# A change to a kernel

A Trainium2 kernel in raw Bass. Each change is traced through the code before it is run; then its result is given, and at the end why.

## The inputs

The reference program's inputs, by name, type and shape:

~~~text
x: float32 [16, 128, 256]
ctx_1024: float32 [16, 128, 256]
g_xattn: float32 [1]
g_ffn: float32 [1]
L0_xattn_ln_g: float32 [256]
L0_xattn_ln_b: float32 [256]
L0_xattn_cln_g: float32 [256]
L0_xattn_cln_b: float32 [256]
L0_xattn_Wq: float32 [256, 1024]
L0_xattn_Wkv: float32 [256, 128]
L0_xattn_Wo: float32 [1024, 256]
L0_xattn_Wff1: float32 [256, 2048]
L0_xattn_Wff2: float32 [1024, 256]
L0_ffn_gate_w: float32 [8, 256]
L0_ffn_up_w: float32 [8, 256, 256]
L0_ffn_up_b: float32 [8, 256]
L0_ffn_down_w: float32 [8, 256, 256]
L0_ffn_down_b: float32 [8, 256]
L0_ffn_sh_up_w: float32 [256, 256]
L0_ffn_sh_up_b: float32 [256]
L0_ffn_sh_down_w: float32 [256, 256]
L0_ffn_sh_down_b: float32 [256]
~~~

## The kernel

This version passes the check below. Parts that the changes do not touch are left out, as marked.

~~~python
from contextlib import ExitStack
import numpy as np
import concourse.bass as bass
from concourse import mybir
F32 = mybir.dt.float32
F32R = mybir.dt.float32r
I32 = mybir.dt.int32
ALU = mybir.AluOpType
ACT = mybir.ActivationFunctionType
AX = mybir.AxisListType
P = 128
NB, D = 16, 256
H, DH = 16, 64
FF = 1024
NE, HID = 8, 256
KT = D // P
NG = NB // 2
GT = 2 * P
NU = 8
# ... lines 20 to 31 left out
def mix_index(name, g, first, last):
    if g is None:
        return MIX_PRO.index(name)
    if first:
        return len(MIX_PRO) + MIX_FIRST.index(name)
    base = len(MIX_PRO) + len(MIX_FIRST) - len(MIX_MID)
    return g * len(MIX_MID) + (base + (MIX_LAST if last else MIX_MID).index(name))
# ... lines 39 to 44 left out
CHUNKS_A = ["wkv", "wq0", "wq1", "ff1_0", "ff2_0", "wo_0", "ff1_1", "ff1_2", "ff2_1", "wo_1", "ff1_3"]
# ... lines 46 to 49 left out
NCA = len(CHUNKS_A)
NPOS = NE + 1
# ... lines 52 to 54 left out
NTS = NB - 2
NCH = 2 * NTS
TILES = NCH + NE - 1
WINDOW = 4
NWIN = (TILES + 1) // WINDOW
# ... lines 60 to 68 left out
def program(nc, x, ctx_in, g_xattn, g_ffn, ln_g, ln_b, cln_g, cln_b, Wq, Wkv, Wo, Wff1, Wff2,
            gate_w, up_w, up_b, down_w, down_b, sh_up_w, sh_up_b, sh_down_w, sh_down_b, out):
    stack = ExitStack()
    with stack:
# ... lines 73 to 87 left out
        ident = sb("ident", [P, P])
# ... lines 89 to 137 left out
        shared_brow, brow = acts[:, 0:D], acts[:, D:D + 2 * NE * D]
        ones, before = vv[0][:, 0, :], vv[0][:, 1, :]
# ... lines 140 to 151 left out
        pack = spare[0:1, 940:940 + NWIN]
        rows_g = spare[:, 0:4 * D].rearrange("p (s n) -> p s n", s=4)
        xg = kz
# ... lines 155 to 160 left out
        norm_rows = nc.dram_tensor("norm_rows", (NTS * P, D), F32).ap()
        slot_rows = nc.dram_tensor("slot_rows", (TILES * P, D), F32).ap()
# ... lines 163 to 169 stand in the diff
        x_in = [sem(f"x_in{g}") for g in range(NG)]
        ctx_loaded = sem("ctx_loaded")
# ... lines 172 to 174 left out
        chunk_split_done = [sem(f"chunk_split_done{n}") for n in range(NCA)]
        ring_hi_done = sem("ring_hi_done")
        ring_ready = sem("ring_ready")
# ... lines 178 to 184 left out
        mix_filled = sem("mix_filled")
# ... lines 186 to 198 left out
        exp_done = sem("exp_done")
# ... lines 200 to 203 left out
        pT_ready = sem("pT_ready")
        pv_filled = sem("pv_filled")
        oh_done = sem("oh_done")
        o_ready = sem("o_ready")
        wo_done = sem("wo_done")
# ... lines 209 to 212 left out
        ff2_done = sem("ff2_done")
        x1_done = sem("x1_done")
# ... lines 215 to 222 left out
        shared_zeroed = sem("shared_zeroed")
        shared_brow_in = sem("shared_brow_in")
        brow_zeroed = sem("brow_zeroed")
# ... lines 226 to 234 left out
        gathered = [sem(f"gathered{i}") for i in range(4)]
        gT_filled = sem("gT_filled")
        xgh_done = sem("xgh_done")
        xg_ready = sem("xg_ready")
        tile_up_filled = sem("tile_up_filled")
# ... lines 240 to 256 left out
        def buffer(n):
            if n < NCA:
                i = n % NSTAGE
                return (stage[:, i, :] if i < 2 else spare[:, (i - 2) * 1024:(i - 1) * 1024]), i
            i = (n - NCA) % 4
# ... lines 262 to 273 stand in the diff
        def back(n):
            if n < 24:
                return xmT_t[:, n // 6, (n % 6) * D:(n % 6 + 1) * D].bitcast(F32)
            return rows_g[:, n - 24, :]
        def chunk_split(n):
            c, (src, _) = CHUNKS_A[n], buffer(n)
            i = int(c[-1])
            if c.startswith("wq"):
                return src, wq[0][:, i, :], wq[1][:, i, :]
            if c.startswith("ff1"):
                w = [t.rearrange("p k (h n) -> p (k h) n", h=2)[:, :, 256 * i:256 * i + 256] for t in wf1]
                return src.rearrange("p (k n) -> p k n", k=4), w[0], w[1]
            w = [t[:, 4 * i:4 * i + 4, :] for t in (wf2 if c.startswith("ff2") else wo)]
            return src.rearrange("p (k n) -> p k n", k=4), w[0], w[1]
        def expert_split(c):
            dst = shared if c == 0 else experts[:, (c - 1) * 2048:c * 2048].rearrange("p (m k n) -> p m k n", m=4, k=KT)
            return buffer(NCA + c)[0].rearrange("p (m k n) -> p m k n", m=2, k=KT), dst
        def chunk_loads(n):
# ... lines 292 to 303 left out
            if name.startswith("ff1"):
                src = Wff1.rearrange("(k p) (h n) -> p k h n", p=P, h=2)[:, :, :, 256 * i:256 * i + 256]
                dst = s.rearrange("p (k h n) -> p k h n", k=KT, h=2)
# ... lines 307 to 311 left out
        def landed(eng, n):
            eng.wait_ge(stage_full[buffer(n)[1]], stage_value(n))
        def split(eng, n):
            eng.wait_ge(chunk_split_done[n] if n < NCA else ring_ready, 1 if n < NCA else n - NCA + 1)
        def halves(bank_ap, two):
            return bank_ap[:, :].rearrange("p (a n) -> p a n", a=two)
        @block.sync
        def _(sp):
# ... lines 320 to 327 left out
            def load_chunk(n):
# ... lines 329 to 332 left out
                for dst, src in chunk_loads(n):
                    sp.dma_start(dst, src).then_inc(stage_full[buf], 16)
# ... lines 335 to 357 left out
            sp.wait_ge(shared_zeroed, 1)
# ... lines 359 to 361 left out
            sp.wait_ge(pT_filled, NG * NU)
# ... lines 363 to 366 left out
            sp.wait_ge(brow_zeroed, 1)
# ... lines 368 to 383 left out
        def _(pool):
            pool.memset(ident[:, :], 0.0).then_inc(ident_done, 1)
            pool.wait_ge(ident_done, 1)
            pool.affine_select(out=ident[:, :], in_=ident[:, :], compare_op=ALU.not_equal, fill=1.0, base=0,
                               pattern=[[-1, P]], channel_multiplier=1).then_inc(ident_done, 1)
            pool.dma_start(dbrow[0:1, :], sh_down_b.rearrange("(a n) -> a n", a=1)).then_inc(dbrow_in, 16)
            pool.dma_start(dbrow[1:NPOS, :], down_b).then_inc(dbrow_in, 16)
# ... lines 391 to 393 left out
            def split_lo(n):
                src, hi, lo = chunk_split(n)
                pool.wait_ge(chunk_hi_done, n)
                pool.tensor_tensor(lo, src, hi.bitcast(F32), ALU.subtract).then_inc(chunk_split_done[n], 1)
            def transposed_lo(dst, count, ready):
# ... lines 399 to 404 stand in the diff
                    pool.wait_ge(rden_done, u + 1)
                    pool.tensor_tensor(pr[:, s % 2], pr[:, s % 2],
                                       rden[:, s % 2, :].unsqueeze(2).broadcast_to((P, 4, P)),
                                       ALU.mult).then_inc(probs_ready, 1)
                    pool.wait_ge(uh_done, u + 1)
                    pool.tensor_tensor(uT[1][:, s % 2, :], uf[:, :], uT[0][:, s % 2, :].bitcast(F32),
# ... lines 411 to 416 stand in the diff
                if not last:
                    transposed_lo(xnT, g * 2 + 4, xnT_ready)
# ... lines 419 to 422 left out
            with pool.Fori(1, NG - 1) as g:
                iteration(g)
            iteration(NG - 1, last=True)
            pool.wait_ge(xnT_ready, NG)
            pool.iota(iota_lo, [[1, P]], base=0, channel_multiplier=0, allow_small_or_imprecise_dtypes=True)
# ... lines 428 to 459 stand in the diff
                if t >= 4:
                    pool.wait_ge(gT_filled, t - 3)
                pool.indirect_dma_start(rows_g[:, t % 4, :], None, norm_rows[:, :],
                                        bass.IndirectOffsetOnAxis(ap=slot_token[:, t:t + 1], axis=0)
                                        ).then_inc(gathered[t % 4], 16)
            pool.wait_ge(gT_filled, TILES)
            for i in range(4):
                pool.wait_ge(y_stored[i], 16 * len(range(i, TILES, 4)))
# ... lines 468 to 475 left out
        def _(act):
# ... lines 477 to 485 left out
            def transposed_hi(name, g, first, last, dst):
                act.wait_ge(mix_freed, mix_index(name, g, first, last) + 1)
                act.activation(dst[:, :, :], tf[:, :, :], ACT.Copy).then_inc(tfh_done, 1)
            def keys_values_hi(g, first, last):
                b = mix_ps[mix_bank("K", g, first, last)]
                act.wait_ge(mix_filled, mix_index("K", g, first, last) + 1)
# ... lines 492 to 497 left out
                act.wait_ge(mix_filled, mix_index("V", g, first, last) + 1)
                act.activation(vv[0][:, :, :], halves(b, 2)[:, :, 0:P], ACT.Copy).then_inc(vh_done, 1)
            def queries_hi(pair, g, first, last):
                b = mix_ps[mix_bank(f"QP{pair}", g, first, last)]
                act.wait_ge(mix_filled, mix_index(f"QP{pair}", g, first, last) + 1)
                act.activation(q[0][:, 2 * pair:2 * pair + 2, :], halves(b, 2), ACT.Copy).then_inc(qh_done, 1)
            def attended_hi(u, very_first):
                act.wait_ge(pv_filled, u + 1)
                if not very_first:
                    act.wait_ge(wo_done, u)
# ... lines 508 to 512 left out
            def probs_hi(u, very_first):
                act.wait_ge(pT_filled, u + 1)
                if not very_first:
                    act.wait_ge(pv_filled, u)
                act.activation(pT[0][:, :], t_ps[:, :], ACT.Copy).then_inc(pTh_done, 1)
            def iteration(g, first=False, last=False):
                for s in range(NU + 2):
# ... lines 520 to 522 left out
                    if 1 <= s <= NU:
                        act.wait_ge(mix_freed, mix_index(f"FF{s - 1}", g, first, last) + 1)
                        if not (first and s < 3):
                            act.wait_ge(ff2_done, u - 2)
                        act.activation(uT[0][:, (s - 1) % 2, :], uf[:, :], ACT.Copy).then_inc(uh_done, 1)
                    if s < NU:
# ... lines 529 to 534 left out
                        done.then_inc(exp_done, 1)
# ... lines 536 to 542 left out
                    if 1 <= s <= NU:
                        probs_hi(u - 1, first and s == 1)
                    if s < NU:
                        b = mix_ps[mix_bank(f"FF{s}", g, first, last)]
                        act.wait_ge(mix_filled, mix_index(f"FF{s}", g, first, last) + 1)
# ... lines 548 to 553 stand in the diff
                        transposed_hi("TXx", g, first, last, xnT[0])
                        keys_values_hi(g, first, last)
# ... lines 556 to 561 stand in the diff
                act.activation(hi, src, ACT.Copy).then_inc(chunk_hi_done, 1)
            split_hi(1)
            split_hi(2)
# ... lines 565 to 571 left out
            with act.Fori(1, NG - 1) as g:
                iteration(g)
            iteration(NG - 1, last=True)
            def up_bias(pos):
                act.activation(bias[:, :, :], cols[:, :, bass.ds(pos + 4, 1)], ACT.Copy).then_inc(bias_done, 1)
            def hidden_hi(step, parity, pos, n):
                act.wait_ge(bias_done, pos + 1)
                for m in range(KT):
                    act.wait_ge(up_filled, step * KT + (m + 1))
                    if not (isinstance(step, int) and step == 0):
                        act.wait_ge(h_ready, step * KT + (m - KT + 1))
                    act.activation(hf[:, m, 0:n], up_ps[2 * parity + m][:, 0:n], ACT.Silu,
                                   bias=bias[:, m, :]).then_inc(silu_done, 1)
                    act.wait_ge(silu_done, step * KT + (m + 1))
                    if m == 0:
                        if isinstance(step, int):
                            if step >= 2:
                                act.wait_ge(dn_filled, USE_DOWN[step - 2] + 2 if step < 6 else USE_DENSE + step - 5)
                        else:
                            act.wait_ge(dn_filled, step + (USE_DENSE - 5))
# ... lines 592 to 627 stand in the diff
                if runs(t - 1):
                    act.wait_ge(hT_filled, t)
                    if not (isinstance(t, int) and t < 3):
                        act.wait_ge(tile_down_filled, t - 2)
                    act.activation(hsT[0][(c + 1) % 2][:, :, :], halves(bank[4 + (c + 1) % 2], 4)[:, 0:2, :], ACT.Copy
# ... lines 633 to 639 left out
            with act.Fori(0, NE // 2 - 1) as i:
# ... lines 641 to 644 left out
        def _(dve):
# ... lines 646 to 694 left out
            def transposed(name, g, first, last, gn):
# ... lines 696 to 699 left out
                dve.wait_ge(mix_filled, n + 1)
# ... lines 701 to 721 left out
            def queries_lo(pair, g, first, last, gn):
                b = mix_ps[mix_bank(f"QP{pair}", g, first, last)]
                dve.wait_ge(qh_done, gn * 4 + (pair + 1))
                dve.tensor_tensor(q[1][:, 2 * pair:2 * pair + 2, :], halves(b, 2),
                                  q[0][:, 2 * pair:2 * pair + 2, :].bitcast(F32), ALU.subtract).then_inc(mix_freed, 1)
            def early_lo(n):
                src, hi, lo = chunk_split(n)
                dve.wait_ge(chunk_hi_done, n)
                dve.tensor_tensor(lo, src, hi.bitcast(F32), ALU.subtract).then_inc(chunk_split_done[n], 1)
# ... lines 731 to 775 left out
            def attended_lo(u):
# ... lines 777 to 781 left out
                done.then_inc(o_ready, 1)
            def x1_split(g, b):
                at = bass.ds(g * GT, GT)
                dve.tensor_scalar(xmT[0][:, :, at], halves(b, KT), 1.0, None, ALU.mult).then_inc(xmh_done, 1)
                dve.wait_ge(xmh_done, g + 1)
                return dve.tensor_tensor(xmT[1][:, :, at], halves(b, KT), xmT[0][:, :, at].bitcast(F32), ALU.subtract)
            def iteration(g, first=False, last=False):
# ... lines 789 to 797 left out
                for s in range(NU + 2):
                    u = g * NU + s
                    if s < NU:
                        dve.wait_ge(scores_filled, u + 1)
                        if not (first and s < 2):
                            dve.wait_ge(exp_done, u - 1)
# ... lines 804 to 809 left out
                    if s == 0 and not first:
                        dve.wait_ge(x1_done, g)
# ... lines 812 to 821 left out
                    if s == 5 and not first:
                        dve.wait_ge(mix_filled, mix_index("X1T", g, first, last) + 1)
# ... lines 824 to 826 left out
                    if s == 7 and not first:
                        b = mix_ps[mix_bank("GL", g, first, last)]
                        dve.wait_ge(mix_filled, mix_index("GL", g, first, last) + 1)
                        dve.tensor_copy(lgT[:, bass.ds(g * GT - GT, GT)], b[0:NE, 0:GT]).then_inc(mix_freed, 1)
                    if s < NU:
                        dve.wait_ge(exp_done, u + 1)
# ... lines 833 to 836 left out
                    if 1 <= s <= NU:
                        dve.wait_ge(pTh_done, u)
                        dve.tensor_tensor(pT[1][:, :], t_ps[:, :], pT[0][:, :].bitcast(F32), ALU.subtract
                                          ).then_inc(pT_ready, 1)
                    small_step()
                    if s < NU:
# ... lines 843 to 849 left out
                        dve.scalar_tensor_tensor(uf[:, :], b[:, 0:GT], 0.5, u1[:, :], ALU.mult, ALU.mult
# ... lines 851 to 860 left out
                    if s == NU and not last:
                        transposed("TXx", g, first, last, g + 1)
                        keys_values_lo(g, first, last, g + 1)
# ... lines 864 to 869 stand in the diff
                                         ).then_inc(x1_done, 1)
            dve.wait_ge(gates_done, 1)
            iteration(0, first=True)
            for g in range(2, NG):
                dve.wait_ge(x_in[g], 16)
            with dve.Fori(1, NG - 1) as g:
                iteration(g)
            iteration(NG - 1, last=True)
# ... lines 878 to 883 left out
            def hidden_lo(step, parity, n):
                for m in range(KT):
                    dve.wait_ge(hh_done, step * KT + (m + 1))
                    dve.tensor_tensor(hh[:, parity, 1, m, 0:n], hf[:, m, 0:n], hh[:, parity, 0, m, 0:n].bitcast(F32),
                                      ALU.subtract).then_inc(h_ready, 1)
# ... lines 889 to 898 left out
            def add_shared(j):
                for half in range(2):
                    add_tiles(USE_DOWN[j] + half, USE_DOWN[j] + half, TPS * j + 2 * half, 0)
            def add_dense(e, parity):
                add_tiles(e + USE_DENSE, USE_DENSE + parity, NTS, e + 1)
            def gate_logits(t0, t1, b, count, filled, copied):
# ... lines 905 to 909 left out
                dve.tensor_tensor(gb[:, T, :], lg[:, T, :], per_tile(g1, t0, t1), ALU.subtract).then_inc(shifted_done, 1)
# ... lines 911 to 924 left out
            def gate_second(t0, t1):
                T = slice(t0, t1)
                link(dve.scalar_tensor_tensor(lg[:, T, :], oh1[:, T, :], -2.0, ga[:, T, :], ALU.mult, ALU.add))
                link(dve.tensor_reduce(g2[:, T], lg[:, T, :], AX.X, ALU.max))
                link(dve.tensor_tensor(gb[:, T, :], lg[:, T, :], per_tile(g2, t0, t1), ALU.is_equal))
                link(dve.tensor_tensor(gb[:, T, :], gb[:, T, :], rio[:, T, :], ALU.mult))
                link(dve.tensor_reduce(g3[:, T], gb[:, T, :], AX.X, ALU.max))
                link(dve.tensor_tensor(lg[:, T, :], rio[:, T, :], per_tile(g3, t0, t1), ALU.is_equal))
            def gate_weights(t0, t1):
                T = slice(t0, t1)
                link(dve.scalar_tensor_tensor(g3[:, T], g1[:, T], 1e-20, g2[:, T], ALU.add, ALU.add))
                link(dve.reciprocal(g3[:, T], g3[:, T]))
                link(dve.tensor_scalar(g3[:, T], g3[:, T], gates[:, 1:2], None, ALU.mult))
                dve.tensor_tensor(g1[:, T], g1[:, T], g3[:, T], ALU.mult)
                link(dve.tensor_tensor(g2[:, T], g2[:, T], g3[:, T], ALU.mult))
# ... lines 940 to 945 stand in the diff
                              lg[:, 0:NTS, :], ALU.add).then_inc(chosen_done, 1)
# ... lines 947 to 957 stand in the diff
            a8, b8, c8 = small[:, 0:NE], small[:, NE:2 * NE], small[:, 2 * NE:3 * NE]
            link(dve.tensor_scalar(a8.bitcast(I32), pos[:, NTS, :], P - 1.0, None, ALU.add))
# ... lines 960 to 967 left out
            link(dve.tensor_tensor(other, ends, c8, ALU.subtract))
            dve.scalar_tensor_tensor(rank[:, :, :], other.unsqueeze(1).broadcast_to((P, NTS, NE)), float(P),
                                     pos[:, 0:NTS, :], ALU.mult, ALU.add).then_inc(dn_freed, 1)
            dve.wait_ge(dn_freed, USE_RANK + 1)
            dve.tensor_tensor(slots8[:, 0:NTS, :], rank[:, :, :], oh1[:, 0:NTS, :], ALU.mult)
            link(dve.tensor_tensor(slots8[:, NTS:NCH, :], rank[:, :, :], lg[:, 0:NTS, :], ALU.mult))
# ... lines 974 to 980 left out
            def hots(w):
# ... lines 982 to 984 left out
                dve.tensor_tensor(hi_hot[w], eq, token.unsqueeze(2).broadcast_to((P, WAVE, TCOLS)), ALU.mult)
                dve.tensor_tensor(lo_hot, flo[:, w * WAVE:(w + 1) * WAVE].unsqueeze(2).broadcast_to((P, WAVE, P)),
                                  iota_lo.unsqueeze(1).broadcast_to((P, WAVE, P)), ALU.is_equal).then_inc(hot_done, 1)
            hots(0)
            hidden_lo(2, 0, ST)
# ... lines 990 to 997 stand in the diff
            link(dve.tensor_scalar(tile_expert, tile_expert, NE - 1.0, None, ALU.min))
            by_window = tile_expert.rearrange("p (w k) -> p w k", k=WINDOW)
            link(dve.tensor_copy(pack, by_window[:, 0:NWIN, 0]))
            for k in range(1, WINDOW + 2):
# ... lines 1002 to 1009 stand in the diff
            dve.wait_ge(bias_stored, 16 * 6)
            x1_split(NG - 1, dn_ps[USE_X1T % 4]).then_inc(dn_freed, 1)
            def last_gate(t):
                if t == 1:
                    dve.wait_ge(last_logits_filled, 1)
                    dve.tensor_copy(last_lgT, bank[6][0:NE, D:2 * D]).then_inc(last_logits_copied, 1)
                if t == 2:
                    gate_logits(NTS, NB, bank[7][:, D:], 2, (last_logits_filled, 2), (last_logits_copied, 2))
# ... lines 1018 to 1021 left out
                if t == 5:
                    gate_weights(NTS, NB)
                    dve.tensor_tensor(oh1[:, NTS:NB, :], oh1[:, NTS:NB, :], per_tile(g1, NTS, NB), ALU.mult)
                    link(dve.tensor_tensor(lg[:, NTS:NB, :], lg[:, NTS:NB, :], per_tile(g2, NTS, NB), ALU.mult))
# ... lines 1026 to 1035 stand in the diff
                                      hsT[0][(c + 1) % 2][:, :, :].bitcast(F32), ALU.subtract).then_inc(hT_ready, 1)
                if runs(t - 2):
                    dve.wait_ge(tile_down_filled, t - 1)
                    b = (c + 2) % 4
                    if isinstance(t, int):
                        if t >= 6:
                            dve.wait_ge(y_stored[b], 16 * ((t - 2) // 4))
                    else:
                        i, j = loop
                        dve.wait_ge(y_stored[b], i * 16)
                    dve.tensor_copy(ys[:, b, :], bank[6 + c % 2][:, 0:D]).then_inc(y_copied, 1)
                if loop is None:
# ... lines 1048 to 1052 left out
            def add_back(t, i=None):
                n = 2 * t
                for c in range(2):
                    if i is None:
                        dve.wait_ge(back_in[t % 3], 32 * (t // 3 + 1))
                        at, src, w = xs[:, t, :], back(n + c), (g1, g2)[c][:, t:t + 1]
                        dve.wait_ge(back_added, n + c) if n + c else None
                    else:
                        dve.wait_ge(back_in[t], i * 32 + 32)
                        at = xs[:, bass.ds(i * 3 + t, 1), :].rearrange("p a n -> p (a n)")
                        src = xmT_t[:, bass.ds(i, 1), (n + c) * D:(n + c + 1) * D].rearrange("p a n -> p (a n)").bitcast(F32)
                        w = (g1, g2)[c][:, bass.ds(i * 3 + t, 1)]
                        if n + c:
                            dve.wait_ge(back_added, i * 6 + (n + c))
                    dve.scalar_tensor_tensor(at, src, w, at, ALU.mult, ALU.add).then_inc(back_added, 1)
            hidden_lo(STEPS + 1, 1, GT)
            add_dense(0, 0)
            with dve.Fori(0, NE // 2 - 1) as i:
# ... lines 1071 to 1078 stand in the diff
        @block.tensor
        def _(pe):
            def matmul3(ps, wts, mov, first, last):
# ... lines 1082 to 1084 left out
            def mix(name, g, first, last):
                n = mix_index(name, g, first, last)
                if not (isinstance(n, int) and n < 3):
                    pe.wait_ge(mix_freed, n - 2)
                return mix_ps[mix_bank(name, g, first, last)]
            def transposes(b, tiles):
                for i in range(2):
                    for k in range(KT):
                        done = pe.transpose(b[:, k * GT + i * P:k * GT + (i + 1) * P], tiles[:, i, k * P:(k + 1) * P],
                                            ident[:, :])
                return done
            def norm_T(name, g, first, last, gn):
# ... lines 1097 to 1099 left out
                transposes(b, xn[:, 0:2] if isx else xn[:, 2:4]).then_inc(mix_filled, 1)
            def keys(g, first, last, gn):
# ... lines 1102 to 1105 left out
                done.then_inc(mix_filled, 1)
            def values(g, first, last, gn):
                b = mix("V", g, first, last)
                for i in range(2):
                    for k in range(KT):
                        done = matmul3(b[:, i * GT:(i + 1) * GT], [t[:, k, i * P:(i + 1) * P] for t in cnT],
                                       [w[:, k, :].unsqueeze(1).broadcast_to((P, 2, P)) for w in wv],
                                       k == 0, k == KT - 1)
                done.then_inc(mix_filled, 1)
            def queries(pair, g, first, last, gn):
                b = mix(f"QP{pair}", g, first, last)
                pe.wait_ge(xnT_ready, gn + 1)
                for i in range(2):
                    m = 2 * pair + i
                    for k in range(KT):
                        done = matmul3(b[:, i * GT:(i + 1) * GT], [w[:, k, m * P:(m + 1) * P] for w in wq],
                                       [t[:, k, :] for t in xnT], k == 0, k == KT - 1)
                done.then_inc(mix_filled, 1)
# ... lines 1124 to 1128 left out
            def attend(u, s, very_first):
                pe.wait_ge(pT_ready, u + 1)
                if not very_first:
                    pe.wait_ge(o_ready, u)
                matmul3(pv_ps[:, :], [t[:, s % 2, :] for t in vv], [t[:, :] for t in pT], True, True
                        ).then_inc(pv_filled, 1)
            def project(u, s, last_of_group):
                pe.wait_ge(o_ready, u + 1)
                b = s % 2
                for m in range(2):
                    done = matmul3(out_ps[:, b * D:(b + 1) * D], [t[:, m, :] for t in oT],
                                   [w[:, 2 * (s // 2) + m, :] for w in wo], False, last_of_group)
                done.then_inc(wo_done, 1)
            def iteration(g, first=False, last=False):
# ... lines 1143 to 1145 left out
                for s in range(NU + 2):
                    u = g * NU + s
                    if s < NU:
                        if not (first and s < 2):
                            pe.wait_ge(exp_done, u - 1)
# ... lines 1151 to 1154 left out
                        if s in (4, 6):
                            pe.wait_ge(mix_freed, mix_index(f"QP{s // 2}", g, first, last) + 1)
# ... lines 1157 to 1168 left out
                    if s == 5 and not first:
                        b = mix("X1T", g, first, last)
                        pe.wait_ge(x1norm_done, g)
                        transposes(b, xn[:, 0:2]).then_inc(mix_filled, 1)
                    if s == 6 and not last:
                        norm_T("TXc", g, first, last, g + 1)
                    if s == 7 and not first:
                        b = mix("GL", g, first, last)
                        pe.wait_ge(gw_done, 2)
                        pe.wait_ge(mix_freed, mix_index("X1T", g, first, last) + 1)
                        logits(b, g - 1).then_inc(mix_filled, 1)
                    if s < NU:
# ... lines 1181 to 1187 left out
                        done.then_inc(mix_filled, 1)
                    if s == NU and not last:
                        norm_T("TXx", g, first, last, g + 1)
                    if 1 <= s <= NU:
                        pe.wait_ge(probs_ready, u)
                        if not (first and s == 1):
                            pe.wait_ge(pT_ready, u - 1)
                        for h in range(4):
                            done = pe.transpose(t_ps[:, h * P:(h + 1) * P], pr[:, (s - 1) % 2, h, :], ident[:, :])
                        done.then_inc(pT_filled, 1)
                    if 2 <= s <= NU:
                        chunk([5, 9][(s - 2) // 4])
                        project(u - 2, s - 2, False)
                    if 1 <= s <= NU:
                        pe.wait_ge(u_ready, u)
                        chunk([4, 8][(s - 1) // 4])
                        if s == 1 and not first:
                            pe.wait_ge(x1_done, g)
# ... lines 1206 to 1208 left out
                                           [w[:, s - 1, :] for w in wf2], s == 1 and b == 0, False)
                        done.then_inc(ff2_done, 1)
# ... lines 1211 to 1220 stand in the diff
            for k in range(KT):
                done = pe.transpose(bank[0][:, k * NROW:(k + 1) * NROW], rows[:, k * P:(k + 1) * P],
                                    ident[0:NROW, 0:NROW])
# ... lines 1224 to 1229 left out
            values(None, False, False, 0)
            split(pe, 1)
            split(pe, 2)
            queries(0, None, False, False, 0)
            queries(1, None, False, False, 0)
            iteration(0, first=True)
            with pe.Fori(1, NG - 1) as g:
# ... lines 1237 to 1266 left out
            def expert_w(e):
                def w(m, k, at, n):
                    first = e * 2048 + ((m * KT + k) * HID + at)
                    return experts[:, first:first + n] if isinstance(e, int) else experts[:, bass.ds(first, n)]
# ... lines 1271 to 1277 left out
            def dense_up(e, parity):
                up(e + STEPS, parity, expert_w(e), NTS * P, GT)
# ... lines 1280 to 1301 stand in the diff
            pe.matmul(b[:, 0:n], before, chosen, start=True, stop=False, skip_group_check=True)
            for d in range(1, NTS + 1):
# ... lines 1304 to 1314 left out
            ids = bank[3]
# ... lines 1316 to 1320 left out
            pe.wait_ge(x1norm_done, NG)
            transposes(b, ct[:, :, :]).then_inc(dn_filled, 1)
            for n in range(NE):
                split(pe, NCA + 1 + n)
            pe.wait_ge(brow_in, 32)
            pe.wait_ge(sorted_done, 1)
            pe.wait_ge(dn_freed, USE_X1T + 1)
# ... lines 1328 to 1346 stand in the diff
                    b = bank[2 + c % 2][:, 0:HID]
                    pe.wait_ge(xg_ready, t + 1)
                    add_bias(b, e * D)
                    for kt in range(KT):
# ... lines 1351 to 1356 stand in the diff
                    for kt in range(KT):
                        done = pe.transpose(b[:, kt * P:(kt + 1) * P], hs[:, (c + 1) % 2, kt * P:(kt + 1) * P], ident[:, :])
                    done.then_inc(hT_filled, 1)
                if loop is None and t == 0:
                    logits(bank[6][:, D:], NG - 1).then_inc(last_logits_filled, 1)
                if loop is None and t == 1:
                    pe.wait_ge(last_logits_copied, 1)
                    for i in range(2):
                        done = pe.transpose(bank[7][:, D + i * NE:D + (i + 1) * NE], last_lgT[:, i * P:(i + 1) * P],
                                            ident[0:NE, 0:NE])
                    done.then_inc(last_logits_filled, 1)
                if runs(t - 2):
                    e = (experts_of >> (SHIFT * k)) & (NE - 1)
                    b = bank[6 + c % 2][:, 0:D]
# ... lines 1371 to 1383 left out
            pe.wait_ge(y_copied, TILES)
# ... lines 1385 to 1408 left out
~~~

## The check

Each version is built for the chip and then run in the instruction-level simulator with its race detector on. The run must end, and the outputs must be finite and agree with the reference within bounds. A version can fail by a data race, a semaphore race, a deadlock, NaN or inf, wrong values, a read of memory that it has not written, or a refusal by the build. The simulator fills memory that was never written with NaN and refuses most reads of bytes that still belong to an earlier tile.

## Change 1, to the kernel above

~~~diff
--- before.py
+++ after.py
@@ -163,7 +163,7 @@
         bias_rows = nc.dram_tensor("bias_rows", (2, 2 * NE + 1, D), F32).ap()
         bank = [stack.enter_context(nc.psum_tensor(f"bank{i}", [P, 512], F32)) for i in range(8)]
         sc_ps, t_ps, pv_ps, out_ps, mix_ps = bank[0:2], bank[2], bank[3], bank[4], bank[5:8]
-        up_ps, dn_ps = bank[0:4], bank[4:8]
+        up_ps, dn_ps = bank[0:4], [*bank[5:8], bank[4]]
         rows_in = sem("rows_in")
         gates_loaded = sem("gates_loaded")
         dbrow_in = sem("dbrow_in")
@@ -262,12 +262,12 @@
             return (stage[:, i, :] if i < 2 else pr.rearrange("p s h n -> p (s h n)") if i == 2
                     else spare[:, 1024:2048]), i
         def tile_loop(eng, step):
-            for t in range(-1, WINDOW + 2):
+            for t in range(-2, WINDOW + 2):
                 step(t, t % 4, None)
-            with eng.Fori(1, (TILES - 3) // WINDOW) as i:
+            with eng.Fori(1, (TILES - 3) // WINDOW - 1) as i:
                 for j in range(WINDOW):
                     step(i * WINDOW + (2 + j), (2 + j) % 4, (i, j))
-            for t in range(TILES - 1, TILES + 2):
+            for t in range(TILES - 1 - WINDOW, TILES + 2):
                 step(t, t % 4, None)
         def runs(t):
             return not isinstance(t, int) or 0 <= t < TILES
@@ -399,6 +399,12 @@
                 pool.wait_ge(tfh_done, count)
                 pool.tensor_tensor(dst[1][:, :, :], tf[:, :, :], dst[0][:, :, :].bitcast(F32), ALU.subtract
                                    ).then_inc(ready, 1)
+            def expert_lo(c):
+                src, dst = expert_split(c)
+                pool.wait_ge(ring_hi_done, c + 1)
+                for m in range(2):
+                    done = pool.tensor_tensor(dst[:, 2 * m + 1], src[:, m], dst[:, 2 * m].bitcast(F32), ALU.subtract)
+                done.then_inc(ring_ready, 1)
             def iteration(g, first=False, last=False):
                 for s in range(NU):
                     u = g * NU + s
@@ -411,6 +417,10 @@
                                        ALU.subtract).then_inc(u_ready, 1)
                     if s == 6 and not last:
                         transposed_lo(cnT, g * 2 + 3, cnT_ready)
+                    if s == 4 and last:
+                        pool.memset(shared_brow.bitcast(F32), 0.0).then_inc(shared_zeroed, 1)
+                    if s == 6 and last:
+                        expert_lo(0)
                     if first:
                         for n in CHUNK_SLOT.get(s, []):
                             split_lo(n)
@@ -428,32 +438,19 @@
             pool.iota(iota_tile, [[1, 40]], base=0, channel_multiplier=0, allow_small_or_imprecise_dtypes=True)
             pool.iota(token, [[P, NTS]], base=0, channel_multiplier=1, allow_small_or_imprecise_dtypes=True
                       ).then_inc(sort_consts, 1)
-            def split_expert(c):
-                src, dst = expert_split(c)
-                landed(pool, NCA + c)
-                if c < 2:
-                    for m in range(2):
-                        done = pool.tensor_scalar(dst[:, 2 * m], src[:, m], 1.0, None, ALU.mult)
-                    done.then_inc(ring_hi_done, 1)
-                pool.wait_ge(ring_hi_done, c + 1)
-                for m in range(2):
-                    done = pool.tensor_tensor(dst[:, 2 * m + 1], src[:, m], dst[:, 2 * m].bitcast(F32), ALU.subtract)
-                done.then_inc(ring_ready, 1)
-            pool.wait_ge(mix_filled, mix_index("QP3", NG - 1, False, True) + 1)
-            pool.memset(shared_brow.bitcast(F32), 0.0).then_inc(shared_zeroed, 1)
-            split_expert(0)
-            pool.wait_ge(mix_filled, mix_index("FF7", NG - 1, False, True) + 1)
-            split_expert(1)
-            pool.wait_ge(ff2_done, NG * NU)
-            pool.wait_ge(wo_done, NG * NU)
+            pool.wait_ge(pv_filled, NG * NU)
             pool.memset(ones.bitcast(F32), 1.0)
-            pool.memset(brow.bitcast(F32), 0.0).then_inc(brow_zeroed, 1)
             pool.memset(before.bitcast(F32), 1.0).then_inc(sort_consts, 1)
             pool.wait_ge(sort_consts, 2)
             pool.affine_select(out=before, in_=before.bitcast(F32), compare_op=ALU.is_gt, fill=0.0,
                                base=0, pattern=[[1, P]], channel_multiplier=-1).then_inc(sort_consts, 1)
-            for c in range(2, NPOS):
-                split_expert(c)
+            for c in range(1, 5):
+                expert_lo(c)
+            pool.wait_ge(ff2_done, NG * NU)
+            pool.wait_ge(wo_done, NG * NU)
+            pool.memset(brow.bitcast(F32), 0.0).then_inc(brow_zeroed, 1)
+            for c in range(5, NPOS):
+                expert_lo(c)
             pool.wait_ge(rows_stored, 16 * (NG - 1))
             pool.wait_ge(sorted_done, 1)
             for t in range(TILES):
@@ -548,6 +545,8 @@
                         if not (first and s == 0):
                             act.wait_ge(u1_done, u)
                         act.activation(th[:, :], b[:, GT:2 * GT], ACT.Tanh, scale=0.5).then_inc(tanh_done, 1)
+                    if s == 5 and last:
+                        expert_hi(0)
                     if s == 6 and not last:
                         transposed_hi("TXc", g, first, last, cnT[0])
                     if s == NU and not last:
@@ -556,6 +555,10 @@
                 if not last:
                     queries_hi(0, g, first, last)
                     queries_hi(1, g, first, last)
+            def expert_hi(c):
+                src, dst = expert_split(c)
+                landed(act, NCA + c)
+                act.activation(dst[:, 0::2], src, ACT.Copy).then_inc(ring_hi_done, 1)
             def split_hi(n):
                 src, hi, _ = chunk_split(n)
                 landed(act, n)
@@ -592,36 +595,30 @@
                     act.activation(hh[:, parity, 0, m, 0:n], hf[:, m, 0:n], ACT.Copy).then_inc(hh_done, 1)
             act.wait_ge(cols_done, 1)
             up_bias(0)
+            expert_hi(1)
+            expert_hi(2)
             act.wait_ge(shifted_done, 1)
             act.activation(ga[:, 0:NTS, :], gb[:, 0:NTS, :], ACT.Exp).then_inc(gexp_done, 1)
+            expert_hi(3)
             act.wait_ge(rows_stored, 16 * (NG - 1))
-            def expert_hi(c):
-                src, dst = expert_split(c)
-                landed(act, NCA + c)
-                act.activation(dst[:, 0::2], src, ACT.Copy).then_inc(ring_hi_done, 1)
             hidden_hi(0, 0, 0, ST)
             act.wait_ge(wo_done, NG * NU)
-            act.wait_ge(ring_hi_done, 2)
-            expert_hi(2)
-            expert_hi(3)
+            for c in (4, 5):
+                expert_hi(c)
             hidden_hi(1, 1, 0, ST)
-            for c in (4, 5, 6):
+            for c in (6, 7):
                 expert_hi(c)
             hidden_hi(2, 0, 0, ST)
-            for c in (7, 8):
-                expert_hi(c)
+            expert_hi(8)
             def tile_step(t, c, loop):
-                if runs(t + 1):
-                    act.wait_ge(gT_filled, t + 2)
-                    if not (isinstance(t, int) and t < 1):
-                        act.wait_ge(tile_up_filled, t)
-                    act.activation(xg[0][:, (c + 1) % 2], halves(bank[(c + 1) % 2], 4)[:, 0:2, :], ACT.Copy
-                                   ).then_inc(xgh_done, 1)
                 if runs(t):
                     act.wait_ge(tile_up_filled, t + 1)
                     if not (isinstance(t, int) and t < 2):
                         act.wait_ge(hT_filled, t - 1)
                     act.activation(hs[:, c % 2, :], bank[2 + c % 2][:, 0:HID], ACT.Silu).then_inc(tile_silu_done, 1)
+                if runs(t + 2):
+                    act.wait_ge(gT_filled, t + 3)
+                    act.activation(xg[0][:, c % 2], halves(bank[c % 2], 4)[:, 0:2, :], ACT.Copy).then_inc(xgh_done, 1)
                 if loop is None and t == 3:
                     act.wait_ge(shifted_done, 2)
                     act.activation(ga[:, NTS:NB, :], gb[:, NTS:NB, :], ACT.Exp).then_inc(gexp_done, 1)
@@ -864,6 +861,9 @@
                 if not last:
                     queries_lo(0, g, first, last, g + 1)
                     queries_lo(1, g, first, last, g + 1)
+                if not last:
+                    residual(g)
+            def residual(g):
                 dve.wait_ge(wo_done, g * NU + NU)
                 at = xs[:, bass.ds(g * 2, 2), :]
                 dve.scalar_tensor_tensor(at, halves(out_ps, 2), gates[:, 0:1], at, ALU.mult, ALU.add
@@ -940,6 +940,7 @@
             gate_logits(0, NTS, dn_ps[USE_LT], 1, (dn_filled, USE_LT + 1), (dn_freed, USE_LT + 1))
             gate_first(0, NTS, 1)
             hidden_lo(0, 0, ST)
+            residual(NG - 1)
             gate_second(0, NTS)
             dve.memset(chosen[:, NTS * NE:].bitcast(F32), 0.0)
             dve.tensor_tensor(chosen[:, 0:NTS * NE].rearrange("p (t e) -> p t e", e=NE), oh1[:, 0:NTS, :],
@@ -947,11 +948,11 @@
             hidden_lo(1, 1, ST)
             link(dve.memset(comb[:, 0, :], 1.0))
             link(dve.tensor_scalar(comb[:, 0, :], comb[:, 0, :], gates[:, 1:2], None, ALU.mult))
-            add_shared(0)
             def last_norm(steps):
                 for k in steps:
                     norm_step(NG + 1, k, 4, 6, None, None, NG - 1, (x1norm_done, NG - 1))
             last_norm(range(0, 6))
+            add_shared(0)
             dve.wait_ge(dn_filled, USE_RANK + 1)
             dve.wait_ge(sort_consts, 3)
             pos = dn_ps[USE_RANK % 4][:, 0:(NTS + 1) * NE].rearrange("p (t e) -> p t e", e=NE)
@@ -990,8 +991,6 @@
             add_shared(1)
             dve.wait_ge(wave_used, 1)
             hots(1)
-            add_shared(2)
-            gate_weights(0, NTS)
             link(dve.tensor_tensor(tile_cmp, iota_tile[0:1, :].unsqueeze(2).broadcast_to((1, 40, NE)),
                                    ends[0:1, :].unsqueeze(1).broadcast_to((1, 40, NE)), ALU.is_ge))
             link(dve.tensor_reduce(tile_expert, tile_cmp, AX.X, ALU.add))
@@ -1002,8 +1001,10 @@
                 link(dve.scalar_tensor_tensor(pack, by_window[:, k // WINDOW:k // WINDOW + NWIN, k % WINDOW],
                                               float(1 << (SHIFT * k)), pack, ALU.mult, ALU.add))
             link(dve.tensor_copy(window, pack))
+            add_shared(2)
             dve.wait_ge(wave_used, 2)
             dve.tensor_copy(slot_token, bank[3][:, 0:TILES]).then_inc(sorted_done, 1)
+            gate_weights(0, NTS)
             last_norm(range(6, LN_STEPS))
             norm_apply(NG + 1, x_tiles(NG - 1), ct[:, :, :], 4, x1norm_done)
             dve.wait_ge(dn_filled, USE_X1T + 1)
@@ -1026,10 +1027,10 @@
                     link(dve.tensor_tensor(comb[:, 1:NPOS, NTS:NB].rearrange("p e t -> p t e"), oh1[:, NTS:NB, :],
                                            lg[:, NTS:NB, :], ALU.add))
             def tile_step(t, c, loop):
-                if runs(t + 1):
-                    dve.wait_ge(xgh_done, t + 2)
-                    dve.tensor_tensor(xg[1][:, (c + 1) % 2], halves(bank[(c + 1) % 2], 4)[:, 0:2, :],
-                                      xg[0][:, (c + 1) % 2].bitcast(F32), ALU.subtract).then_inc(xg_ready, 1)
+                if runs(t + 2):
+                    dve.wait_ge(xgh_done, t + 3)
+                    dve.tensor_tensor(xg[1][:, c % 2], halves(bank[c % 2], 4)[:, 0:2, :], xg[0][:, c % 2].bitcast(F32),
+                                      ALU.subtract).then_inc(xg_ready, 1)
                 if runs(t - 1):
                     dve.wait_ge(hTh_done, t)
                     dve.tensor_tensor(hsT[1][(c + 1) % 2][:, :, :], halves(bank[4 + (c + 1) % 2], 4)[:, 0:2, :],
@@ -1071,8 +1072,8 @@
                 for j in range(2):
                     hidden_lo(i * 2 + (STEPS + 2 + j), j, GT)
                     add_dense(i * 2 + (1 + j), (1 + j) % 2)
-                for t in range(3):
-                    add_back(t, i)
+                    for t in ((0,), (1, 2))[j]:
+                        add_back(t, i)
             add_dense(NE - 1, 1)
             for t in range(9, NTS):
                 add_back(t)
@@ -1211,10 +1212,11 @@
                 if not last:
                     keys(g, first, last, g + 1)
                 attend(g * NU + (NU - 1), NU - 1, False)
-                if not last:
-                    values(g, first, last, g + 1)
-                    queries(0, g, first, last, g + 1)
-                    queries(1, g, first, last, g + 1)
+                if last:
+                    return
+                values(g, first, last, g + 1)
+                queries(0, g, first, last, g + 1)
+                queries(1, g, first, last, g + 1)
                 project(g * NU + (NU - 1), NU - 1, True)
             pe.wait_ge(ident_done, 2)
             pe.wait_ge(rows_in, 16 * 7)
@@ -1280,22 +1282,22 @@
             def dense_down(e, parity):
                 pe.wait_ge(h_ready, e * KT + (STEPS * KT + KT))
                 down(e + STEPS, parity, expert_w(e), e * D + NE * D, down_bank(e + USE_DENSE, parity), 0)
-            pe.wait_ge(exp_done, NG * NU)
-            pe.wait_ge(pT_ready, NG * NU)
-            pe.wait_ge(o_ready, NG * NU)
             pe.wait_ge(mix_freed, len(MIX_PRO) + len(MIX_FIRST) + (NG - 2) * len(MIX_MID) + len(MIX_LAST))
-            pe.wait_ge(x1_done, NG)
             b = down_bank(USE_LT)
             for t in range(NTS):
                 done = pe.transpose(b[:, t * NE:(t + 1) * NE], lgT[:, t * P:(t + 1) * P], ident[0:NE, 0:NE])
             done.then_inc(dn_filled, 1)
             split(pe, NCA)
+            pe.wait_ge(exp_done, NG * NU)
             shared_up(0)
+            project(NG * NU - 1, NU - 1, True)
+            pe.wait_ge(pT_ready, NG * NU)
             shared_up(1)
             pe.wait_ge(shared_brow_in, 32)
             pe.wait_ge(sort_consts, 3)
             shared_down(0)
             b = down_bank(USE_RANK)
+            pe.wait_ge(x1_done, NG)
             n = (NTS + 1) * NE
             pe.wait_ge(sort_consts, 3)
             pe.wait_ge(chosen_done, 1)
@@ -1328,19 +1330,9 @@
             experts_of = None
             def tile_step(t, c, loop):
                 nonlocal experts_of
-                k = loop[1] if loop else t - 2 if t < WINDOW + 2 else t - 2 - (NWIN - 1) * WINDOW
-                if runs(t + 1):
-                    g = (c + 1) % 4
-                    if loop:
-                        pe.wait_ge(gathered[g], loop[0] * 16 + 16 * ((3 + loop[1]) // 4 + 1))
-                    else:
-                        pe.wait_ge(gathered[g], 16 * ((t + 1) // 4 + 1))
-                    b = bank[(c + 1) % 2]
-                    for kt in range(KT):
-                        done = pe.transpose(b[:, kt * P:(kt + 1) * P], rows_g[:, g, kt * P:(kt + 1) * P], ident[:, :])
-                    done.then_inc(gT_filled, 1)
-                if (isinstance(t, int) and t in (-1, TILES - 1)) or (loop and loop[1] == 0):
-                    w = loop[0] if loop else 0 if t < 0 else NWIN - 1
+                k = loop[1] if loop else t - 2 if t < 2 else (t - 2) % WINDOW
+                if t == -1 if loop is None and t < WINDOW else k == 0:
+                    w = loop[0] if loop else max(t - 2, 0) // WINDOW
                     experts_of = pe.value_load(window[0:1, bass.ds(w, 1)], min_val=0, max_val=(1 << (6 * SHIFT)) - 1)
                 if runs(t):
                     e = (experts_of >> (SHIFT * (k + 2))) & (NE - 1)
@@ -1351,6 +1343,13 @@
                         done = matmul3(b, [x[:, c % 2, kt, :] for x in xg], [expert_w(e)(a, kt, 0, HID) for a in range(2)],
                                        False, kt == KT - 1)
                     done.then_inc(tile_up_filled, 1)
+                if runs(t + 2):
+                    g = (c + 2) % 4
+                    pe.wait_ge(gathered[g], loop[0] * 16 + 32 if loop else 16 * ((t + 2) // 4 + 1))
+                    b = bank[c % 2]
+                    for kt in range(KT):
+                        done = pe.transpose(b[:, kt * P:(kt + 1) * P], rows_g[:, g, kt * P:(kt + 1) * P], ident[:, :])
+                    done.then_inc(gT_filled, 1)
                 if runs(t - 1):
                     pe.wait_ge(tile_silu_done, t)
                     b = bank[4 + (c + 1) % 2]
~~~

### Trace

1. Hunks in order.
- `dn_ps` becomes banks 5, 6, 7, 4.
- `tile_loop` runs -2..5, then Fori 1..6, then 30..36.
- Pool gains `expert_lo`, a memset of `shared_brow` at s==4 and chunk 0 lo at s==6 of the last group. `split_expert` goes, and `brow` is zeroed after chunk 4.
- ACT does all expert hi halves: chunk 0 at s==5 of the last group, then 1, 2, 3, then 4/5, 6/7, 8. Its tile step fills `xg` for t+2.
- DVE: `residual(NG-1)` after `hidden_lo(0)`; `add_shared(0)`, `add_shared(2)` and `gate_weights` later; tile step for t+2; `add_back` spread out.
- PE: the last `project` goes after `shared_up(0)`; waits are re-placed; the tile step transposes t+2 with new `k` and window loads.

2. Loop coverage. TILES = 35, NWIN = 9. The peeled steps give t = -2..5. The Fori gives i = 1..6 with t = 4i+2+j, so 6..29. The tail is 30..36. Every t appears once. Inside the loop t+2 reaches 31, so `runs` returning True for a register value is right.

3. Does the window register hold the right expert? At t=-1, w = 0. For t=0 and 1, k = -2 and -1, giving shifts 0 and 1 units. For t=2..5, k = 0..3 and tile t uses field k+2 = t. The load test for t<4 is t==-1; at 4 and 5 k is 2 and 3, so no load. At t=6, w=1 and field 2 is tile 6. At t=30, k=0 and w=28//4=7, field 2 is tile 30. At t=34, w=8; at 35 and 36 tiles 33 and 34 use fields 1 and 2. All match.

4. Gathers. In the loop tile t+2 = 4i+4+j sits in slot (c+2)%4 = j and is that slot's use number i+2, so `loop[0] * 16 + 32` is exact. At t=-2, slot 0 needs 16; at t=-1, slot 1 needs 16; at t=30, slot 0 needs 16*(32//4+1) = 144. The pool reuses a slot after `gT_filled >= t-3`, the transpose of tile t-4. This closes.

5. Banks 0 and 1. PE at step t writes bank t%2 with tile t+2, over tile t. The same step waited `xg_ready, t + 1`, which DVE raises after its read, itself after ACT's `xgh_done`. At t=-2 and -1 the earlier readers are the Silus of the shared steps; `dn_freed, USE_X1T + 1` comes from DVE after `hidden_lo(2, 0, ST)`, which waited for ACT. Bank 3 is covered by `sorted_done`.

6. The removed `tile_up_filled, t` wait. ACT now overwrites the `xg` slot of tile t and needs tile t's up matmuls done. The Silu branch above waits `tile_up_filled, t + 1`. Among the steps that fill `xg`, it is absent only at t=-2 and -1, where no tile used the slot. DVE's lo half follows through `xgh_done, t + 3`.

7. Deadlock among tile steps? PE step t needs `xg_ready` t+1, from DVE step t-2, from ACT step t-2, from PE step t-2. Down of t-2 needs `hT_ready` t-1, from DVE step t-1, whose `xgh_done` t+2 rests on PE's transpose at step t-1. Each edge points to an earlier step or earlier code of the same step. No cycle.

8. Does the open `out_ps` group survive? Bank 4 holds ff2 plus seven projections. The logit transposes go to `dn_ps[0]` = bank 5, and `shared_up(0)` to banks 0 and 1. A first matmul clears bits only within its own bank, per the Trainium skill's PSUM page, so the sum survives. `shared_down(0)` most naturally takes uses 1 and 2, banks 6 and 7, and rank takes use 3, bank 4. PE waits `x1_done, NG` before rank's first matmul, so DVE's residual read is over. The USE constants are left out.

9. Banks 0..3 for shared ups: `exp_done, NG * NU` precedes `shared_up(0)`. `project` waits `o_ready, u + 1` = NG*NU, closing bank 3, and `pT_ready` closes bank 2, before `shared_up(1)`.

10. `residual(NG - 1)` waits `wo_done` NG*NU. PE reaches that project after `shared_up(0)`, which needs `ring_ready` 1 and no result of the residual. `last_norm` reads the new xs; between them stand the `link` calls of `gate_second` and the comb ops. An earlier DVE wait for x1_done NG would hang, but lines 878 to 883 are left out.

11. Chunk 0 early. ACT's `expert_hi(0)` stands after `mix_filled` FF5. PE needs QP3 freed at s==6, and that wait stands above the mix block, so QP3 was issued by s==5 and before FF5. The shared hi write is past the last wq read. Pool's memset at s==4 follows `uh_done`, hence FF4 freed; lines 1157 to 1168 are left out. Pool lo(0) at s==6 needs ACT at s==5; no loop.

12. Expert destinations. ACT's chunks 1 and 2 follow its read of FF7; chunk 3 follows `shifted_done`, which follows logit transposes issued after the last ff2 matmul; chunks 4 and up follow `wo_done`. If the region holds wf1, wf2, wo in that order this fits. Pool's lo half always follows `ring_hi_done`. The layout lines are left out, as is any overlap of `hh` with `oT`, which the late project still reads.

13. Could SP block on `brow_zeroed` before it loads chunk 4? Pool now zeroes `brow` after `expert_lo(4)`, which needs chunk 4 landed. Lines 363 to 366 between `pT_filled` and `brow_zeroed` are left out. If chunk 4 loads only later, pool, ACT and SP hang in a ring. Nothing printed decides it; the stop at exactly chunk 4 fits a loader that issues it earlier.

14. Remaining moves. `pv_filled, NG * NU` covers the readers of `vv[0]` before `ones` and `before`. `window` is copied under `link` before `sorted_done`, so rows_g slot 3 may overwrite `pack`. `gate_weights` still precedes `add_back`. `add_back` keeps order 0, 1, 2, so `back_added` values hold.

15. Forecast. The printed indices, counts and bank hand-overs all close. The riskiest new access is the last projection into bank 4 after bank reuse has begun, closed by the rotated `dn_ps` and `x1_done, NG` before rank. The main residual risks are a hang through the unseen loader order and an overlap race; a pass is more likely.

Verdict before the run: it passes the check (chance of passing: 69 in 100).

### Result

The version passed the check.

## Why change 1 passed

A near version deadlocked:

~~~text
DeadlockException: Deadlock detected!
simulate(): machine quiescent with 16 timeline(s) still parked — deadlock:
  The program has branches, so an instruction said to be still to come may never run.
  Core 0: PE is stuck at I-5611 (Matmult, kernel.py:1351): gathered3 (Sem191) is 128 and must be >= 144. Everything found on this core that adds to it has run; PL I-571 (DMACopy, kernel.py:459) is the last in program order.
  Core 0: PL is stuck at I-587 (EventSemaphore, just before kernel.py:469): y_stored0 (Sem202) is 128 and must be >= 144. SP I-219 (DMACopy, kernel.py:375) would add 16, but comes 1 instruction after I-217, where SP is stuck.
  Core 0: SP is stuck at I-217 (DMACopy, ke
~~~

From that version to this one:

~~~diff
--- before.py
+++ after.py
@@ -265,8 +265,8 @@
             for t in range(-2, WINDOW + 2):
                 step(t, t % 4, None)
-            with eng.Fori(1, (TILES - 3) // WINDOW) as i:
+            with eng.Fori(1, (TILES - 3) // WINDOW - 1) as i:
                 for j in range(WINDOW):
                     step(i * WINDOW + (2 + j), (2 + j) % 4, (i, j))
-            for t in range(TILES - 1, TILES + 2):
+            for t in range(TILES - 1 - WINDOW, TILES + 2):
                 step(t, t % 4, None)
         def runs(t):
@@ -1331,7 +1331,7 @@
             def tile_step(t, c, loop):
                 nonlocal experts_of
-                k = loop[1] if loop else t - 2 if t < WINDOW + 2 else t - 2 - (NWIN - 1) * WINDOW
-                if (isinstance(t, int) and t in (-1, TILES - 1)) or (loop and loop[1] == 0):
-                    w = loop[0] if loop else 0 if t < 0 else NWIN - 1
+                k = loop[1] if loop else t - 2 if t < 2 else (t - 2) % WINDOW
+                if t == -1 if loop is None and t < WINDOW else k == 0:
+                    w = loop[0] if loop else max(t - 2, 0) // WINDOW
                     experts_of = pe.value_load(window[0:1, bass.ds(w, 1)], min_val=0, max_val=(1 << (6 * SHIFT)) - 1)
                 if runs(t):
~~~

The pipeline now transposes two tiles ahead, and `runs(t)` returns True for every register value, so the loop must stop while t+2 is still a tile. TILES is 35, the tiles being 0 to 34. `eng.Fori(1, (TILES - 3) // WINDOW - 1)` gives i = 1 to 6, t = 6 to 29, so t+2 ends at 31. Steps 30 to 36 are Python integers, for which `runs(t + 2)` is false from t = 33.

The near version ran i up to 7, t up to 33. At i = 7, j = 3 it transposed tile 35: g is 3 and the wait is 7*16 + 32 = 144. Slot 3 gets only tiles 3, 7 to 31, eight gathers or 128. That is the message's "gathered3 (Sem191) is 128 and must be >= 144", with the last Pool DMA that adds to it already run. SP and Pool, the latter on `y_stored0` at 128 of 144, are likely parked downstream of PE.

Peeling 30 to 33 also needs a window load at t = 30, the first step of the tail. The new `k == 0` test loads w = 7 there and w = 8 at t = 34. The counting rule comes from the code; the stuck wait comes from the message.

The trace in hindsight. The forecast was right. Step 2 decided it: loop steps 6 to 29, t+2 at most 31, so the unconditional True is sound. Steps 3 and 4 close the tail's window loads and gather counts, although step 15 names another place, the late projection into bank 4, as the riskiest. Steps 8 (the USE constants), 10 (an earlier wait for `x1_done`), 11, 12 (the weight layout, `hh` against `oT`) and 13 (the loader's order before `brow_zeroed`) rested on left-out lines. The pass settles for the simulator that no hang came from step 10 or 13 and that no overlap from step 8, 11 or 12 was caught. It settles nothing about the chip, which is not run.

To carry over. When a software pipeline looks one step further ahead, recompute the largest index that the register-driven loop reaches where its guard is always True, and compare that slot's wait with the number of producers. When steps move from the loop to a peeled tail, recheck the state that the loop reloaded for them.
